# A change to a kernel

A Trainium2 kernel in Tile for eight cores. Each change is traced through the code before it is run; then its result is given, and at the end why.

## The inputs

The reference program's inputs, by name, type and shape, before any split over the cores:

~~~text
x: bfloat16 [4, 384, 64, 64]
L0_conv_ln_w: bfloat16 [384]
L0_conv_ln_b: bfloat16 [384]
L0_conv_in_proj_w: bfloat16 [1536, 384]
L0_conv_conv_w: bfloat16 [768, 1, 4]
L0_conv_conv_b: bfloat16 [768]
L0_conv_x_proj_w: bfloat16 [56, 768]
L0_conv_dt_w: bfloat16 [768, 24]
L0_conv_dt_b: bfloat16 [768]
L0_conv_A_log: bfloat16 [768, 16]
L0_conv_D: bfloat16 [768]
L0_conv_out_proj_w: bfloat16 [384, 768]
L1_conv_w_qkv: bfloat16 [1152, 384]
L1_conv_b_qkv: bfloat16 [1152]
L1_conv_w_proj: bfloat16 [384, 384]
L1_conv_b_proj: bfloat16 [384]
L1_conv_rel_bias: bfloat16 [12, 7, 7]
~~~

## The kernel

This version passes the check below. Parts that the changes do not touch are left out, as marked.

~~~python
from concourse import mybir
import concourse.bass as bass
from concourse.masks import make_identity
BF = mybir.dt.bfloat16
F32 = mybir.dt.float32
ALU = mybir.AluOpType
AF = mybir.ActivationFunctionType
AX = mybir.AxisListType
T = 512
NCH = 8
NS = 16
EPS = 1e-5
NEG = -1.0e30
# ... lines 14 to 25 left out
def kernel(tc, ins, outs):
    nc = tc.nc
    out = outs[0]
    V, S, G, PE = nc.vector, nc.scalar, nc.gpsimd, nc.tensor
    pid = nc.partition_id()
    half = pid % 2
# ... lines 32 to 39 left out
    dg_dram = [nc.dram_tensor(f"dg_dram{k}", [128, NS, 4, 128], BF) for k in range(2)]
    bias_dram = nc.dram_tensor("bias_dram", [64, 12 * 14 * 14], BF)
    v_dram = nc.dram_tensor("v_dram", [2660, 12 * 33], BF)
    with tc.sbuf_pool(name="const", bufs=1) as cp, tc.sbuf_pool(name="big", bufs=1) as bigp:
        ident = cp.tile([128, 128], BF, name="ident")
        make_identity(nc, ident[:])
        ones = cp.tile([128, 128], BF, name="ones")
        V.memset(ones[:], 1.0)
        mhalf = cp.tile([128, 4], F32, name="mhalf")
        V.memset(mhalf[:], -0.5)
        R = bigp.tile([128, 3, 70, 64], BF, name="R")
        Gs = cp.tile([128, 3, 384], F32, name="Gs")
        wqT = cp.tile([128, 3, 1152], BF, name="wqT")
        wpT = cp.tile([128, 3, 384], BF, name="wpT")
        bqkv = cp.tile([128, 9], F32, name="bqkv")
        bproj = cp.tile([128, 3], F32, name="bproj")
        WT = cp.tile([128, 3, 768], BF, name="WT")
        wbias = cp.tile([128, 6], F32, name="wbias")
        cwd = cp.tile([128, 3, 4, 128], BF, name="cwd")
        Dd = cp.tile([128, 3, 128], BF, name="Dd")
        An = cp.tile([128, 3, NS], F32, name="An")
        cb = cp.tile([128, 3], F32, name="cb")
        dtb = cp.tile([128, 3], F32, name="dtb")
        xpT = cp.tile([128, 3, 80], BF, name="xpT")
        dtT = cp.tile([24, 384], BF, name="dtT")
        opT = cp.tile([128, 3, 384], BF, name="opT")
        so1 = cp.tile([128, 3, 2], F32, name="so1")
        so2 = cp.tile([128, 3, 2], F32, name="so2")
        xsum = cp.tile([128, 3, NCH], F32, name="xsum")
# ... lines 69 to 204 stand in the diff
                return R[:, :, 3 + 8 * k : 11 + 8 * k, :].rearrange("p c a b -> p c (a b)")
            def f_g(k):
                g = p1.tile([128, 3, T], BF, tag="g", name="g")
                st[k]["g"] = g
                for ct in range(3):
                    V.tensor_scalar(out=g[:, ct, :], in0=rows(k)[:, ct, :], scalar1=so1[:, ct, 0:1],
                                    scalar2=so1[:, ct, 1:2], op0=ALU.mult, op1=ALU.add)
            def f_sq(k):
                sq = p1.tile([128, 3, T], BF, tag="sq", name="sq")
                st[k]["sq"] = sq
                S.activation(out=sq[:], in_=st[k]["g"][:], func=AF.Square)
            def f_stat(k):
                d = st[k]
                ps = psm.tile([128, 4, 2], F32, tag="m", name="ps_stat")
                d["ps_stat"] = ps
                for b in range(4):
                    for q, src in enumerate((d["g"], d["sq"])):
                        for ct in range(3):
                            PE.matmul(ps[:, b, q : q + 1], lhsT=src[:, ct, b * 128 : (b + 1) * 128], rhs=ones[:, 0:1],
                                      start=(ct == 0), stop=(ct == 2))
            def f_var(k):
                d = st[k]
                m = p2.tile([128, 4, 2], F32, tag="lnm", name="lnm")
                V.tensor_scalar(out=m[:], in0=d["ps_stat"][:], scalar1=1.0 / 384.0, scalar2=None, op0=ALU.mult)
                v = p2.tile([128, 4], F32, tag="lnv", name="lnv")
                V.scalar_tensor_tensor(out=v[:], in0=m[:, :, 0], scalar=-1.0, in1=m[:, :, 0], op0=ALU.mult, op1=ALU.mult)
                V.scalar_tensor_tensor(out=v[:], in0=m[:, :, 1], scalar=EPS, in1=v[:], op0=ALU.add, op1=ALU.add)
                d["lnv"] = v
            def f_pow(k):
# ... lines 234 to 240 left out
            def f_rbp(k):
# ... lines 242 to 245 left out
            def f_rb(k):
# ... lines 247 to 250 left out
            def f_xr(k):
# ... lines 252 to 261 left out
            def f_inp(k, i):
                ps = psm.tile([128, T], F32, tag="m", name="ps_in")
                st[k]["in", i] = ps
                for ct in range(3):
                    PE.matmul(ps[:], lhsT=WT[:, ct, i * 128 : (i + 1) * 128], rhs=st[k]["xr"][:, ct, :], start=(ct == 0),
                              stop=(ct == 2))
            def f_xb(k, i):
                S.activation(out=st[k]["xb"][:, i, 3 : T + 3], in_=st[k].pop(("in", i))[:], func=AF.Identity,
                             bias=wbias[:, i : i + 1])
            def f_conv(k, i):
                ps = psm.tile([128, T], F32, tag="m", name="ps_cv")
                st[k]["cv", i] = ps
                for kk in range(4):
                    PE.matmul(ps[:], lhsT=cwd[:, i, kk, :], rhs=st[k]["xb"][:, i, kk : kk + T], start=(kk == 0), stop=(kk == 3))
            def f_xc(k, i):
                d = st[k]
                if i == 0:
                    d["xc"] = p3.tile([128, 3, T], BF, tag="xc", name="xc")
                S.activation(out=d["xc"][:, i, :], in_=d.pop(("cv", i))[:], func=AF.Silu, bias=cb[:, i : i + 1])
            def f_zs(k, i):
                d = st[k]
                if i == 0:
                    d["zs"] = p3.tile([128, 3, T], BF, tag="zs", bufs=4, name="zs")
                S.activation(out=d["zs"][:, i, :], in_=d.pop(("in", 3 + i))[:], func=AF.Silu, bias=wbias[:, 3 + i : 4 + i])
            def f_xdp(k):
                ps = psm.tile([128, T], F32, tag="m", name="ps_xd")
                st[k]["ps_xd"] = ps
                for i in range(3):
                    PE.matmul(ps[0:80, :], lhsT=xpT[:, i, :], rhs=st[k]["xc"][:, i, :], start=(i == 0), stop=(i == 2))
            def f_xd(k):
                d = st[k]
                xd = p2.tile([80, T], BF, tag="xd", name="xd")
                d["xd"] = xd
                S.copy(out=xd[:], in_=d["ps_xd"][0:80, :])
            def f_xdx(k):
                with tc.collective(replica_groups=RG, shared_outs=[xd_dram[k][:, :, :]], sems=1) as c:
                    inc = c.remote_dma_broadcast_einops(xd_dram[k][:, :, :], st[k]["xd"][:], remote_sem=c.sems[0],
                                                        repeat="R p f -> S R p f")
                    c.wait_inc(c.sems[0], inc, acquire=[xd_dram[k][:, :, :]])
            def f_xdl(k):
                xdp = p1.tile([80, T], BF, tag="xdp", name="xdp")
                st[k]["xdp"] = xdp
                nc.sync.dma_start(out=xdp[:], in_=xd_dram[k][bass.ds(partner, 1)].rearrange("o p f -> (o p) f"))
            def f_xs(k):
                xs = p2.tile([80, T], BF, tag="xs", name="xs")
                st[k]["xs"] = xs
                V.tensor_tensor(out=xs[:], in0=st[k]["xd"][:], in1=st[k]["xdp"][:], op=ALU.add)
            def f_bc(k):
                xs = st[k]["xs"]
                nc.sync.dma_start(out=cc_dram[k][:, :], in_=xs[64:80, :])
                fl = dg_dram[k % 2][:, :, :, :].flatten()
                for q in range(4):
                    dst = bass.AP(tensor=fl.tensor, offset=fl.offset + q * 4 * 512,
                                  ap=[[512, 4], [128, 4], [NS * 512 + 1, 128], [1, 1]])
                    nc.sync.dma_start(out=dst, in_=xs[32 + 4 * q : 36 + 4 * q, :].rearrange("n (b t) -> n b t", b=4).unsqueeze(3),
                                      allow_slow_non_contiguous=True)
            def f_load(k, q):
# ... lines 319 to 322 left out
                Cb = p3.tile([128, 4, T], BF, tag="Cb", name="Cb")
                d["Cb", q] = Cb
                nc.sync.dma_start(out=Cb[:], in_=cc_dram[k][4 * q : 4 * q + 4, :].unsqueeze(0).to_broadcast([128, 4, T]))
            def f_dtp(k, i):
                ps = psm.tile([128, T], F32, tag="m", name="ps_dt")
                st[k]["dtp", i] = ps
                PE.matmul(ps[:], lhsT=dtT[:, i * 128 : (i + 1) * 128], rhs=st[k]["xs"][0:24, :], start=True, stop=True)
            def f_sp(k, i):
                d = st[k]
                if i == 0:
                    d["dt"] = p2.tile([128, 3, T], BF, tag="dt", name="dtt")
                S.activation(out=d["dt"][:, i, :], in_=d.pop(("dtp", i))[:], func=AF.Softplus, bias=dtb[:, i : i + 1])
            def f_u(k):
                d = st[k]
                u = p1.tile([128, 3, T], BF, tag="u", name="u")
                V.tensor_tensor(out=u[:], in0=d["dt"][:], in1=d["xc"][:], op=ALU.mult)
                d["u"] = u
            def f_utp(k, b):
                d = st[k]
                if b == 0:
                    d["uT"] = p2.tile([128, 4, 384], BF, tag="uT", name="uT")
                ps = psm.tile([128, 384], BF, tag="m", name="ps_u")
                d["utp", b] = ps
                for i in range(3):
                    PE.transpose(ps[:, i * 128 : (i + 1) * 128], d["u"][:, i, b * 128 : (b + 1) * 128], ident[:])
            def f_ut(k, b):
                d = st[k]
                S.copy(out=d["uT"][:, b, :], in_=d.pop(("utp", b))[:])
            def f_a0p(k):
                d = st[k]
                t = p1.tile([128, 3, NS], F32, tag="a0p", name="a0p")
                G.tensor_tensor(out=t[:], in0=An[:], in1=d["dt"][:, :, 0:1].to_broadcast([128, 3, NS]), op=ALU.mult)
                d["a0p"] = t
            def f_a0(k):
                d = st[k]
                t = p2.tile([128, 3, NS], F32, tag="a0", name="a0")
                S.activation(out=t[:], in_=d["a0p"][:], func=AF.Exp)
# ... lines 360 to 366 stand in the diff
                d = st[k]
                if i == 0:
                    d["yz"] = p1.tile([128, 3, T], BF, tag="yz", name="yz")
                V.tensor_tensor(out=d["yz"][:, i, :], in0=d["y"][i][:], in1=d["zs"][:, i, :], op=ALU.mult)
            def f_op(k, c):
                ps = psm.tile([128, T], F32, tag="m", name="ps_op")
                st[k]["op", c] = ps
                for i in range(3):
                    PE.matmul(ps[:], lhsT=opT[:, i, c * 128 : (c + 1) * 128], rhs=st[k]["yz"][:, i, :], start=(i == 0),
                              stop=(i == 2))
            def f_own(k, c):
                d = st[k]
                if c == 0:
                    d["own"] = p1.tile([128, 3, T], BF, tag="own", name="own")
                S.copy(out=d["own"][:, c, :], in_=d.pop(("op", c))[:])
            def f_pox(k):
                with tc.collective(replica_groups=RG, shared_outs=[po_dram[k][:, :, :, :]], sems=1) as c:
                    inc = c.remote_dma_broadcast_einops(po_dram[k][:, :, :, :], st[k]["own"][:], remote_sem=c.sems[0],
                                                        repeat="R p t f -> S R p t f")
                    c.wait_inc(c.sems[0], inc, acquire=[po_dram[k][:, :, :, :]])
            def f_pol(k):
                pt = p1.tile([128, 3, T], BF, tag="pt", name="pt")
                st[k]["pt"] = pt
                nc.sync.dma_start(out=pt[:], in_=po_dram[k][bass.ds(partner, 1)].rearrange("o p t f -> (o p) t f"))
            def f_resp(k, c):
                d = st[k]
# ... lines 393 to 397 left out
            def f_res(k, c):
                ps = st[k].pop(("rp", c))
                S.activation(out=rows(k)[:, c, :], in_=ps[:], func=AF.Identity, accum_out=xsum[:, c, k : k + 1])
                jk = p1.tile([128, T], BF, tag="jk", name="jk")
                S.activation(out=jk[:], in_=ps[:], func=AF.Square, accum_out=xsq[:, c, k : k + 1])
            dA, bps, hs, hCs = {}, {}, {}, {}
            def e_exp(j):
                k, n, i = j // 48, j % 48 // 3, j % 3
                t = p2.tile([128, T], BF, tag="dA", bufs=LA + 2, name="dA")
                S.activation(out=t[:], in_=st[k]["dt"][:, i, :], func=AF.Exp, scale=An[:, i, n : n + 1])
                dA[j] = t
            def e_b(j):
# ... lines 410 to 415 left out
                if k > 0:
                    PE.matmul(t[:, 0:1], lhsT=ident[:], rhs=d["ah", n // 4][:, i, n % 4 : n % 4 + 1], start=False, stop=True)
                bps[j] = t
            def e_scan(j):
                k, n, i = j // 48, j % 48 // 3, j % 3
                if i == 0:
                    hs[k, n] = p3.tile([128, 3, T], BF, tag="h", name="h")
                V.tensor_tensor_scan(out=hs[k, n][:, i, :], data0=dA.pop(j)[:], data1=bps.pop(j)[:], initial=0.0,
                                     op0=ALU.mult, op1=ALU.add)
            def e_hc(k, n):
                h = hs.pop((k, n))
                t = p3.tile([128, 3, T], BF, tag="hC", name="hC")
                G.tensor_tensor(out=t[:], in0=h[:],
                                in1=st[k]["Cb", n // 4][:, n % 4, :].unsqueeze(1).to_broadcast([128, 3, T]), op=ALU.mult)
                if k < NCH - 1:
                    G.tensor_copy(carry[:, :, n], h[:, :, T - 1])
                hCs[k, n] = t
            def e_y(k, n):
                d = st[k]
                if n == 0:
                    d["y"] = [psy.tile([128, T], F32, tag=f"y{i}", name=f"y{i}") for i in range(3)]
                    for i in range(3):
                        PE.matmul(d["y"][i][:], lhsT=Dd[:, i, :], rhs=d["xc"][:, i, :], start=True, stop=False)
                t = hCs.pop((k, n))
                for i in range(3):
                    PE.matmul(d["y"][i][:], lhsT=ident[:], rhs=t[:, i, :], start=False, stop=(n == NS - 1))
# ... lines 442 to 562 stand in the diff
                for qi in range(8):
# ... lines 564 to 580 stand in the diff
                        if s % 3 == 2:
# ... lines 582 to 596 stand in the diff
            p = NCH - 1
            for i in range(3):
                f_yz(p, i)
            for i in range(3):
                f_op(p, i)
                f_own(p, i)
            f_pox(p)
            f_pol(p)
            for i in range(3):
                f_resp(p, i)
                f_res(p, i)
        with (
            tc.sbuf_pool(name="a1", bufs=1) as a1,
            tc.sbuf_pool(name="a2", bufs=2) as a2,
            tc.sbuf_pool(name="a3", bufs=3) as a3,
            tc.psum_pool(name="pS", bufs=3) as pS,
            tc.psum_pool(name="pT", bufs=2) as pT,
            tc.psum_pool(name="pO", bufs=1) as pO,
            tc.psum_pool(name="pM", bufs=2) as pM,
        ):
            bm = a1.tile([128, 12, 196], BF, name="bm")
            for hf in range(2):
                nc.sync.dma_start(out=bm[64 * hf : 64 * hf + 64], in_=bias_dram[:, :].rearrange("p (h k) -> p h k", h=12))
            for c in range(3):
                G.tensor_copy(R[:, c, 0:3, :], R[:, c, 3:4, :].to_broadcast([128, 3, 64]))
                G.tensor_copy(R[:, c, 67:70, :], R[:, c, 66:67, :].to_broadcast([128, 3, 64]))
# ... lines 623 to 695 left out
            def tile_begin(ti):
# ... lines 697 to 713 left out
                for ab in range(2):
                    for j in range(2):
                        off = ((br * 8 + 7 * j) * 70 + cbk * 16 + 8 * ab) * VE
                        src = bass.AP(tensor=vflat.tensor, offset=vflat.offset + off,
# ... lines 718 to 720 left out
                ctx["nm", ti] = a2.tile([128, 12], F32, tag="nm", name="nm")
            def stage_a(ti, g):
                br, cbk = tiles[ti]
                nm = ctx["nm", ti]
# ... lines 725 to 730 left out
                    ps = pS.tile([128, 196], F32, tag="S", name="psS")
# ... lines 732 to 740 left out
                pt_ps = pT.tile([128, 4, 2, 128], BF, tag="pt", name="pt_ps")
# ... lines 742 to 782 left out
            def band_end(br):
# ... lines 784 to 792 left out
                ev = a2.tile([128, 8, 3, 512], BF, tag="ev", name="ev")
                with tc.collective(replica_groups=RG, shared_outs=[ev[:]], sems=1) as c:
                    inc = c.remote_dma_broadcast_einops(ev[:], fin[:], remote_sem=c.sems[0], repeat="R p t f -> S p R t f")
                    c.wait_inc(c.sems[0], inc, acquire=[ev[:]])
                for r in range(8):
                    r0 = (r % 2) * 32 + br * 8
# ... lines 799 to 819 left out
    def tile(self, shape, dtype, tag=None, name=None):
        return self.pool.tile(shape, dtype, tag=self.tag, name=name)
~~~

## The check

Each version is built for the chip and then run in the instruction-level simulator with its race detector on. The run must end, and the outputs must be finite and agree with the reference within bounds. A version can fail by a data race, a semaphore race, a deadlock, NaN or inf, wrong values, a read of memory that it has not written, or a refusal by the build. The simulator fills memory that was never written with NaN and refuses most reads of bytes that still belong to an earlier tile. Tile gives a tile its slot at its first write; tiles of one tag take their slots in the order in which the code first writes them, while other ready work may be reordered; a deadlock over slots is found when the kernel is built.

## Change 1, to the kernel above

~~~diff
--- before.py
+++ after.py
@@ -69,136 +69,161 @@
         xsq = cp.tile([128, 3, NCH], F32, name="xsq")
         carry = cp.tile([128, 3, NS], F32, name="carry")
         def finish_stats(sp, pp, mean_e2, so):
+            ps = pp.tile([128, 3, 2], F32, tag="misc", name="gst")
             for m in range(3):
-                ps = pp.tile([128, 512], F32, tag="misc", name="gst")
-                for k in range(3):
-                    PE.matmul(ps[:, 0:2], lhsT=Gs[:, k, m * 128 : (m + 1) * 128], rhs=mean_e2[:, k, :],
+                for k in range(3):
+                    PE.matmul(ps[:, m, :], lhsT=Gs[:, k, m * 128 : (m + 1) * 128], rhs=mean_e2[:, k, :],
                               start=(k == 0), stop=(k == 2))
-                g = sp.tile([128, 2], F32, tag="gstat", name="gstat")
-                V.tensor_copy(g[:], ps[:, 0:2])
-                v = sp.tile([128, 1], F32, tag="gvar", name="gvar")
-                V.tensor_tensor(out=v[:], in0=g[:, 0:1], in1=g[:, 0:1], op=ALU.mult)
-                V.tensor_tensor(out=v[:], in0=g[:, 1:2], in1=v[:], op=ALU.subtract)
-                V.tensor_scalar(out=v[:], in0=v[:], scalar1=EPS, scalar2=None, op0=ALU.add)
-                G.tensor_tensor(out=so[:, m, 0:1], in0=v[:], in1=mhalf[:, 0:1], op=ALU.pow)
-                V.scalar_tensor_tensor(out=so[:, m, 1:2], in0=g[:, 0:1], scalar=-1.0, in1=so[:, m, 0:1],
-                                       op0=ALU.mult, op1=ALU.mult)
+            g = sp.tile([128, 3, 2], F32, name="gstat")
+            V.tensor_copy(g[:], ps[:])
+            v = sp.tile([128, 3], F32, name="gvar")
+            V.scalar_tensor_tensor(out=v[:], in0=g[:, :, 0], scalar=-1.0, in1=g[:, :, 0], op0=ALU.mult, op1=ALU.mult)
+            V.scalar_tensor_tensor(out=v[:], in0=g[:, :, 1], scalar=EPS, in1=v[:], op0=ALU.add, op1=ALU.add)
+            G.tensor_tensor(out=so[:, :, 0], in0=v[:], in1=mhalf[:, 0:3], op=ALU.pow)
+            V.scalar_tensor_tensor(out=so[:, :, 1], in0=g[:, :, 0], scalar=-1.0, in1=so[:, :, 0], op0=ALU.mult, op1=ALU.mult)
         with tc.sbuf_pool(name="prep", bufs=1) as wp, tc.psum_pool(name="prepps", bufs=2) as pp:
+            wrow = wp.tile([128, 2, 3, 384], BF, name="wrow")
+            wsrc = ins["L0_conv_in_proj_w"].rearrange("(j hh t p) c -> hh p j t c", j=2, hh=2, p=128)
+            for j in range(2):
+                nc.sync.dma_start(out=wrow[:, j], in_=wsrc[bass.ds(half, 1), :, j].rearrange("o p t c -> (o p) t c"))
+            for ct, hf in ((0, 0), (1, 0), (0, 1), (2, 0), (1, 1), (2, 1)):
+                nc.sync.dma_start(
+                    out=R[:, ct, 3 + 32 * hf : 35 + 32 * hf, :],
+                    in_=x[0, ct * 128 : (ct + 1) * 128, 32 * hf : 32 * hf + 32, :],
+                )
             M = wp.tile([32, 384], F32, name="M")
-            G.memset(M[:], 1.0)
+            G.memset(M[:], (1.0 / 12.0) ** 0.5)
             G.affine_select(out=M[:], in_=M[:], pattern=[[1, 384]], compare_op=ALU.is_ge, fill=0.0, base=0,
                             channel_multiplier=-12)
             G.affine_select(out=M[:], in_=M[:], pattern=[[-1, 384]], compare_op=ALU.is_ge, fill=0.0, base=11,
                             channel_multiplier=12)
-            for k in range(3):
-                ps = pp.tile([128, 512], F32, tag="misc", name="psG")
-                PE.matmul(ps[:, 0:384], lhsT=M[:, k * 128 : (k + 1) * 128], rhs=M[:, :], start=True, stop=True)
-                V.tensor_scalar(out=Gs[:, k, :], in0=ps[:, 0:384], scalar1=1.0 / 12.0, scalar2=None, op0=ALU.mult)
-            wrow = wp.tile([128, 2, 3, 384], BF, name="wrow")
-            wsrc = ins["L0_conv_in_proj_w"].rearrange("(j hh t p) c -> hh p j t c", j=2, hh=2, p=128)
-            for j in range(2):
-                nc.sync.dma_start(out=wrow[:, j], in_=wsrc[bass.ds(half, 1), :, j].rearrange("o p t c -> (o p) t c"))
-            for ct in range(3):
-                for hf in range(2):
-                    nc.sync.dma_start(
-                        out=R[:, ct, 3 + 32 * hf : 35 + 32 * hf, :],
-                        in_=x[0, ct * 128 : (ct + 1) * 128, 32 * hf : 32 * hf + 32, :],
-                    )
             def vec3(name, src, n=3):
                 t = wp.tile([128, n], BF, name=name + "_bf")
                 nc.scalar.dma_start(out=t[:], in_=src.rearrange("(t p) -> p t", p=128))
                 return t
             lnw = vec3("lnw", ins["L0_conv_ln_w"])
+            lnwf = wp.tile([128, 3], F32, name="lnwf"); G.tensor_copy(lnwf[:], lnw[:])
             lnb = vec3("lnb", ins["L0_conv_ln_b"])
-            t = vec3("cb", ins["L0_conv_conv_b"]); V.tensor_copy(cb[:], t[:])
-            t = vec3("dtb", ins["L0_conv_dt_b"]); V.tensor_copy(dtb[:], t[:])
-            Dv = vec3("Dv", ins["L0_conv_D"])
-            Dvf = wp.tile([128, 3], F32, name="Dvf"); V.tensor_copy(Dvf[:], Dv[:])
-            t = vec3("bqkv", ins["L1_conv_b_qkv"], 9); V.tensor_copy(bqkv[:], t[:])
-            t = vec3("bproj", ins["L1_conv_b_proj"]); V.tensor_copy(bproj[:], t[:])
-            lnwf = wp.tile([128, 3], F32, name="lnwf"); V.tensor_copy(lnwf[:], lnw[:])
             cw = wp.tile([128, 3, 4], BF, name="cw")
             nc.scalar.dma_start(out=cw[:], in_=ins["L0_conv_conv_w"].rearrange("(t p) o k -> p t (o k)", p=128))
-            cwf = wp.tile([128, 3, 4], F32, name="cwf"); V.tensor_copy(cwf[:], cw[:])
+            cwf = wp.tile([128, 3, 4], F32, name="cwf"); G.tensor_copy(cwf[:], cw[:])
+            t = vec3("cb", ins["L0_conv_conv_b"]); G.tensor_copy(cb[:], t[:])
+            xprow = wp.tile([56, 384], BF, name="xprow")
+            nc.scalar.dma_start(out=xprow[:], in_=ins["L0_conv_x_proj_w"][:, :])
+            dtrow = wp.tile([128, 3, 24], BF, name="dtrow")
+            nc.scalar.dma_start(out=dtrow[:], in_=ins["L0_conv_dt_w"].rearrange("(t p) r -> p t r", p=128))
+            t = vec3("dtb", ins["L0_conv_dt_b"]); G.tensor_copy(dtb[:], t[:])
             al = wp.tile([128, 3, NS], BF, name="al")
             nc.scalar.dma_start(out=al[:], in_=ins["L0_conv_A_log"].rearrange("(t p) n -> p t n", p=128))
-            S.activation(out=An[:], in_=al[:], func=AF.Exp)
-            V.tensor_scalar(out=An[:], in0=An[:], scalar1=-1.0, scalar2=None, op0=ALU.mult)
-            WTr = wp.tile([128, 3, 768], BF, name="WTr")
-            for k in range(3):
-                ps = pp.tile([128, 768], BF, tag="tr", name="psT")
-                for i in range(6):
-                    PE.transpose(ps[:, i * 128 : (i + 1) * 128], wrow[:, i // 3, i % 3, k * 128 : (k + 1) * 128], ident[:])
-                S.copy(out=WTr[:, k, :], in_=ps[:])
-                V.tensor_scalar(out=WT[:, k, :], in0=ps[:], scalar1=lnwf[:, k : k + 1], scalar2=None, op0=ALU.mult)
-            psb = pp.tile([128, 512], F32, tag="misc", name="psb")
-            for i in range(6):
-                for k in range(3):
-                    PE.matmul(psb[:, i : i + 1], lhsT=WTr[:, k, i * 128 : (i + 1) * 128], rhs=lnb[:, k : k + 1],
-                              start=(k == 0), stop=(k == 2))
-            V.tensor_copy(wbias[:], psb[:, 0:6])
-            for hf in range(2):
-                ps = pp.tile([128, 512], F32, tag="misc", name="pscm")
-                for k in range(3):
-                    PE.matmul(ps[:, 0:384], lhsT=ones[:], rhs=WT[:, k, hf * 384 : (hf + 1) * 384],
-                              start=(k == 0), stop=(k == 2))
-                cm = wp.tile([128, 384], F32, tag="cm", name="cm")
-                V.tensor_copy(cm[:], ps[:, 0:384])
-                for k in range(3):
-                    V.scalar_tensor_tensor(out=WT[:, k, hf * 384 : (hf + 1) * 384], in0=cm[:], scalar=-1.0 / 384.0,
-                                           in1=WT[:, k, hf * 384 : (hf + 1) * 384], op0=ALU.mult, op1=ALU.add)
-            for dt in range(3):
-                for k in range(4):
-                    V.tensor_scalar(out=cwd[:, dt, k, :], in0=ident[:], scalar1=cwf[:, dt, k : k + 1], scalar2=None,
-                                    op0=ALU.mult)
-                V.tensor_scalar(out=Dd[:, dt, :], in0=ident[:], scalar1=Dvf[:, dt : dt + 1], scalar2=None, op0=ALU.mult)
-            xprow = wp.tile([56, 384], BF, name="xprow")
-            nc.scalar.dma_start(out=xprow[:], in_=ins["L0_conv_x_proj_w"][:, :])
-            V.memset(xpT[:], 0.0)
-            ps = pp.tile([128, 768], BF, tag="tr", name="psT2")
-            for dt in range(3):
-                PE.transpose(ps[:, dt * 64 : dt * 64 + 56], xprow[:, dt * 128 : (dt + 1) * 128], ident[0:56, 0:56])
-            for dt in range(3):
-                V.tensor_copy(xpT[:, dt, 0:24], ps[:, dt * 64 : dt * 64 + 24])
-                V.tensor_copy(xpT[:, dt, 32:48], ps[:, dt * 64 + 24 : dt * 64 + 40])
-                V.tensor_copy(xpT[:, dt, 64:80], ps[:, dt * 64 + 40 : dt * 64 + 56])
-            dtrow = wp.tile([128, 3, 24], BF, name="dtrow")
-            nc.scalar.dma_start(out=dtrow[:], in_=ins["L0_conv_dt_w"].rearrange("(t p) r -> p t r", p=128))
-            ps = pp.tile([128, 768], BF, tag="tr", name="psT3")
-            for dt in range(3):
-                PE.transpose(ps[0:24, dt * 128 : (dt + 1) * 128], dtrow[:, dt, :], ident[:])
-            V.tensor_copy(dtT[:], ps[0:24, 0:384])
+            Dv = vec3("Dv", ins["L0_conv_D"])
+            Dvf = wp.tile([128, 3], F32, name="Dvf"); G.tensor_copy(Dvf[:], Dv[:])
+            t = vec3("bqkv", ins["L1_conv_b_qkv"], 9); G.tensor_copy(bqkv[:], t[:])
+            t = vec3("bproj", ins["L1_conv_b_proj"]); G.tensor_copy(bproj[:], t[:])
+            zt = wp.tile([128, 2048], BF, name="zt")
+            G.memset(zt[:], 0.0)
+            for par in range(2):
+                for q in range(4):
+                    nc.sync.dma_start(out=dg_dram[par][:, 4 * q : 4 * q + 4].rearrange("p n b t -> p (n b t)"), in_=zt[:])
+            negt = wp.tile([64, 12 * 14 * 14], BF, name="negt")
+            G.memset(negt[:], NEG)
+            nc.sync.dma_start(out=bias_dram[:, :], in_=negt[:])
             me1 = wp.tile([128, 3, 2], F32, name="me1")
-            acc = wp.tile([128, 2, 2], F32, name="acc")
-            for ct in range(3):
-                if ct == 1:
-                    for hf in range(2):
-                        xs = R[:, ct, 3 + 32 * hf : 35 + 32 * hf, :]
-                        jk = wp.tile([128, 2048], BF, tag="jk", bufs=2, name="jk")
-                        S.activation(out=jk[:], in_=xs, func=AF.Identity, accum_out=acc[:, 0, hf : hf + 1])
-                        jk = wp.tile([128, 2048], BF, tag="jk", bufs=2, name="jk")
-                        S.activation(out=jk[:], in_=xs, func=AF.Square, accum_out=acc[:, 1, hf : hf + 1])
-                    V.tensor_reduce(out=me1[:, ct, :], in_=acc[:], axis=AX.X, op=ALU.add)
-                    V.tensor_scalar(out=me1[:, ct, :], in0=me1[:, ct, :], scalar1=1.0 / 4096.0, scalar2=None, op0=ALU.mult)
-                    continue
-                st = wp.tile([128, 8, 6], F32, tag="bst", bufs=2, name="bst")
-                for q in range(8):
-                    V.bn_stats(out=st[:, q, :], in_=R[:, ct, 3 + q * 8 : 11 + q * 8, :].rearrange("p a b -> p (a b)"))
-                mv = wp.tile([128, 2], F32, tag="mv", name="mv")
-                V.bn_aggr(out=mv[:], in_=st[:])
-                V.tensor_copy(me1[:, ct, 0:1], mv[:, 0:1])
+            acc = wp.tile([128, 2, 3], F32, name="acc")
+            me2a = wp.tile([128, 2], F32, name="me2a")
+            def bn(ct, st, q):
+                V.bn_stats(out=st[:, q, :], in_=R[:, ct, 3 + q * 8 : 11 + q * 8, :].rearrange("p a b -> p (a b)"))
+            def bn_end(ct, st, n, frac):
+                mv = wp.tile([128, 2], F32, tag="mv", bufs=2, name="mv")
+                V.bn_aggr(out=mv[:], in_=st[:, 0:n])
                 V.scalar_tensor_tensor(out=me1[:, ct, 1:2], in0=mv[:, 0:1], scalar=mv[:, 0:1], in1=mv[:, 1:2],
                                        op0=ALU.mult, op1=ALU.add)
-            finish_stats(wp, pp, me1, so1)
+                V.tensor_copy(me1[:, ct, 0:1], mv[:, 0:1])
+            def act_stats(ct, r0, r1, slot):
+                xs = R[:, ct, 3 + r0 : 3 + r1, :]
+                for q, f in enumerate((AF.Identity, AF.Square)):
+                    jk = wp.tile([128, 2048], BF, tag="jk", bufs=2, name="jk")
+                    S.activation(out=jk[:, 0 : (r1 - r0) * 64], in_=xs, func=f, accum_out=acc[:, q, slot : slot + 1])
+            with tc.manual_schedule(engines={mybir.EngineType.DVE, mybir.EngineType.Activation, mybir.EngineType.Pool}):
+                st0 = wp.tile([128, 8, 6], F32, name="st0")
+                st2 = wp.tile([128, 8, 6], F32, name="st2")
+                for k in range(3):
+                    ps = pp.tile([128, 512], F32, tag="misc", name="psG")
+                    PE.matmul(ps[:, 0:384], lhsT=M[:, k * 128 : (k + 1) * 128], rhs=M[:, :], start=True, stop=True)
+                    S.copy(out=Gs[:, k, :], in_=ps[:, 0:384])
+                WTr = wp.tile([128, 3, 768], BF, name="WTr")
+                for k in range(3):
+                    ps = pp.tile([128, 768], BF, tag="tr", name="psT")
+                    for i in range(6):
+                        PE.transpose(ps[:, i * 128 : (i + 1) * 128], wrow[:, i // 3, i % 3, k * 128 : (k + 1) * 128], ident[:])
+                    S.copy(out=WTr[:, k, :], in_=ps[:])
+                    V.tensor_scalar(out=WT[:, k, :], in0=ps[:], scalar1=lnwf[:, k : k + 1], scalar2=None, op0=ALU.mult)
+                for q in range(4):
+                    bn(0, st0, q)
+                for hf in range(2):
+                    ps = pp.tile([128, 512], F32, tag="misc", name="pscm")
+                    for k in range(3):
+                        PE.matmul(ps[:, 0:384], lhsT=ones[:], rhs=WT[:, k, hf * 384 : (hf + 1) * 384],
+                                  start=(k == 0), stop=(k == 2))
+                    cm = wp.tile([128, 384], F32, tag="cm", bufs=2, name="cm")
+                    S.activation(out=cm[:], in_=ps[:, 0:384], func=AF.Copy, scale=-1.0 / 384.0)
+                    for k in range(3):
+                        G.tensor_tensor(out=WT[:, k, hf * 384 : (hf + 1) * 384], in0=cm[:],
+                                        in1=WT[:, k, hf * 384 : (hf + 1) * 384], op=ALU.add)
+                act_stats(1, 0, 32, 0)
+                for dt in range(3):
+                    for k in range(4):
+                        G.tensor_scalar(out=cwd[:, dt, k, :], in0=ident[:], scalar1=cwf[:, dt, k : k + 1], scalar2=None,
+                                        op0=ALU.mult)
+                    G.tensor_scalar(out=Dd[:, dt, :], in0=ident[:], scalar1=Dvf[:, dt : dt + 1], scalar2=None, op0=ALU.mult)
+                for q in range(4, 8):
+                    bn(0, st0, q)
+                bn_end(0, st0, 8, 1.0)
+                V.memset(xpT[:], 0.0)
+                psb = pp.tile([128, 512], F32, tag="misc", name="psb")
+                for i in range(6):
+                    for k in range(3):
+                        PE.matmul(psb[:, i : i + 1], lhsT=WTr[:, k, i * 128 : (i + 1) * 128], rhs=lnb[:, k : k + 1],
+                                  start=(k == 0), stop=(k == 2))
+                V.tensor_copy(wbias[:], psb[:, 0:6])
+                ps = pp.tile([128, 768], BF, tag="tr", name="psT2")
+                for dt in range(3):
+                    PE.transpose(ps[:, dt * 64 : dt * 64 + 56], xprow[:, dt * 128 : (dt + 1) * 128], ident[0:56, 0:56])
+                pv = ps[:, 0:192].rearrange("p (t c) -> p t c", t=3)
+                V.tensor_copy(xpT[:, :, 0:24], pv[:, :, 0:24])
+                V.tensor_copy(xpT[:, :, 32:48], pv[:, :, 24:40])
+                V.tensor_copy(xpT[:, :, 64:80], pv[:, :, 40:56])
+                for q in range(4):
+                    bn(2, st2, q)
+                ps = pp.tile([128, 768], BF, tag="tr", name="psT3")
+                for dt in range(3):
+                    PE.transpose(ps[0:24, dt * 128 : (dt + 1) * 128], dtrow[:, dt, :], ident[:])
+                V.tensor_copy(dtT[:], ps[0:24, 0:384])
+                S.activation(out=An[:], in_=al[:], func=AF.Exp)
+                G.tensor_scalar(out=An[:], in0=An[:], scalar1=-1.0, scalar2=None, op0=ALU.mult)
+                act_stats(1, 32, 64, 1)
+                act_stats(2, 48, 64, 2)
+                for q in range(4, 6):
+                    bn(2, st2, q)
+                mv = wp.tile([128, 2], F32, tag="mv", bufs=2, name="mv")
+                V.bn_aggr(out=mv[:], in_=st2[:, 0:6])
+                V.scalar_tensor_tensor(out=me2a[:, 1:2], in0=mv[:, 0:1], scalar=mv[:, 0:1], in1=mv[:, 1:2],
+                                       op0=ALU.mult, op1=ALU.add)
+                V.tensor_copy(me2a[:, 0:1], mv[:, 0:1])
+                V.tensor_scalar(out=me2a[:], in0=me2a[:], scalar1=0.75, scalar2=None, op0=ALU.mult)
+                V.tensor_tensor(out=me1[:, 1, :], in0=acc[:, :, 0], in1=acc[:, :, 1], op=ALU.add)
+                V.tensor_scalar(out=me1[:, 1, :], in0=me1[:, 1, :], scalar1=1.0 / 4096.0, scalar2=None, op0=ALU.mult)
+                V.scalar_tensor_tensor(out=me1[:, 2, :], in0=acc[:, :, 2], scalar=1.0 / 4096.0, in1=me2a[:],
+                                       op0=ALU.mult, op1=ALU.add)
+                finish_stats(wp, pp, me1, so1)
         LA, LB = 16, 2
         NJ = NCH * 48
         with (
-            tc.sbuf_pool(name="m1", bufs=1) as p1,
-            tc.sbuf_pool(name="m2", bufs=2) as p2,
-            tc.sbuf_pool(name="m3", bufs=3) as p3,
-            tc.psum_pool(name="psy", bufs=1) as psy,
-            tc.psum_pool(name="psb", bufs=3) as psbp,
-            tc.psum_pool(name="psm", bufs=2) as psm,
+            tc.sbuf_pool(name="m1", bufs=1, reuse_waits="tile") as p1,
+            tc.sbuf_pool(name="m2", bufs=2, reuse_waits="tile") as p2,
+            tc.sbuf_pool(name="m3", bufs=3, reuse_waits="tile") as p3,
+            tc.psum_pool(name="psy", bufs=1, reuse_waits="tile") as psy,
+            tc.psum_pool(name="psb", bufs=3, reuse_waits="tile") as psbp,
+            tc.psum_pool(name="psm", bufs=2, reuse_waits="tile") as psm,
         ):
             st = [dict() for _ in range(NCH)]
             def rows(k):
@@ -360,7 +385,7 @@
                 d["a0"] = t
             def f_ah(k, q):
                 d = st[k]
-                t = p2.tile([128, 3, 4], BF, tag="ah", name="ah")
+                t = p3.tile([128, 3, 4], BF, tag="ah", name="ah")
                 G.tensor_tensor(out=t[:], in0=d["a0"][:, :, 4 * q : 4 * q + 4], in1=carry[:, :, 4 * q : 4 * q + 4], op=ALU.mult)
                 d["ah", q] = t
             def f_yz(k, i):
@@ -442,121 +467,114 @@
             ev = {}
             def at(slot, f, *args):
                 ev.setdefault(slot, []).append((f, args))
-            for k in range(NCH):
+            bursts = []
+            def place_pre1(b0, p):
+                at(b0 + 0, f_g, p)
+                at(b0 + 1, f_sq, p)
+                at(b0 + 4, f_stat, p)
+                at(b0 + 7, f_var, p)
+                at(b0 + 8, f_pow, p)
+                at(b0 + 13, f_rbp, p)
+                at(b0 + 14, f_rb, p)
+                at(b0 + 15, f_xr, p)
+                for i in range(3):
+                    at(b0 + 16 + i, f_inp, p, i)
+                    at(b0 + 17 + i, f_xb, p, i)
+                    at(b0 + 23 + i, f_conv, p, i)
+                    at(b0 + 24 + i, f_xc, p, i)
+                    at(b0 + 26 + i, f_inp, p, 3 + i)
+                    at(b0 + 27 + i, f_zs, p, i)
+                at(b0 + 30, f_xdp, p)
+                at(b0 + 31, f_xd, p)
+                at(b0 + 33, f_xdx, p)
+            def place_pre2(b0, p):
+                at(b0 + 19, f_dtp, p, 0)
+                at(b0 + 19, f_dtp, p, 1)
+                at(b0 + 20, f_sp, p, 0)
+                at(b0 + 20, f_sp, p, 1)
+                at(b0 + 22, f_dtp, p, 2)
+                at(b0 + 23, f_sp, p, 2)
+                at(b0 + 26, f_u, p)
+                at(b0 + 27, f_a0p, p)
+                at(b0 + 31, f_a0, p)
+                for b in range(4):
+                    at(b0 + 32 + b, f_utp, p, b)
+                    at(b0 + 33 + b, f_ut, p, b)
+                bursts.append((b0 + 20, b0 + 30))
+            at(0, f_g, 1)
+            at(0, f_sq, 1)
+            at(1, f_stat, 1)
+            at(2, f_var, 1)
+            at(2, f_pow, 1)
+            at(4, f_rbp, 1)
+            at(4, f_rb, 1)
+            at(5, f_xr, 1)
+            for i in range(3):
+                at(6 + i, f_inp, 1, i)
+                at(7 + i, f_xb, 1, i)
+                at(9 + i, f_conv, 1, i)
+                at(10 + i, f_xc, 1, i)
+                at(13 + i, f_inp, 1, 3 + i)
+                at(14 + i, f_zs, 1, i)
+            bursts.append((10, 17))
+            at(12, f_xdp, 1)
+            at(13, f_xd, 1)
+            at(14, f_xdx, 1)
+            at(21, f_xdl, 1)
+            at(25, f_xs, 1)
+            at(26, f_bc, 1)
+            place_pre1(8, 2)
+            place_pre2(8, 1)
+            for k in range(1, NCH):
                 b0 = 48 * k
-                if k > 0:
-                    p = k - 1
-                    for i in range(3):
-                        at(b0 + 6 + i, f_yz, p, i)
-                        at(b0 + 10 + i, f_op, p, i)
-                        at(b0 + 12 + i, f_own, p, i)
-                        at(b0 + 38 + i, f_resp, p, i)
-                        at(b0 + 39 + i, f_res, p, i)
-                    at(b0 + 17, f_pox, p)
-                    at(b0 + 33, f_pol, p)
+                p = k - 1
+                for i in range(3):
+                    at(b0 + 6 + i, f_yz, p, i)
+                    at(b0 + 10 + i, f_op, p, i)
+                    at(b0 + 12 + i, f_own, p, i)
+                    at(b0 + 36 + 3 * i, f_resp, p, i)
+                    at(b0 + 37 + 3 * i, f_res, p, i)
+                at(b0 + 17, f_pox, p)
+                at(b0 + 32, f_pol, p)
                 if k + 1 < NCH:
                     p = k + 1
-                    at(b0 + 0, f_xdl, p)
-                    at(b0 + 5, f_xs, p)
-                    at(b0 + 6, f_bc, p)
-                    at(b0 + 19, f_dtp, p, 0)
-                    at(b0 + 19, f_dtp, p, 1)
-                    at(b0 + 20, f_sp, p, 0)
-                    at(b0 + 20, f_sp, p, 1)
-                    at(b0 + 22, f_dtp, p, 2)
-                    at(b0 + 23, f_sp, p, 2)
-                    at(b0 + 26, f_u, p)
-                    at(b0 + 27, f_a0p, p)
-                    at(b0 + 32, f_a0, p)
-                    for b in range(4):
-                        at(b0 + 32 + b, f_utp, p, b)
-                        at(b0 + 33 + b, f_ut, p, b)
-                    for q in range(4):
-                        at(b0 + 48 + 12 * q - 4, f_ah, p, q)
+                    at(b0 + 2, f_xdl, p)
+                    at(b0 + 6, f_xs, p)
+                    at(b0 + 7, f_bc, p)
+                    place_pre2(b0, p)
                 if k + 2 < NCH:
-                    p = k + 2
-                    at(b0 + 0, f_g, p)
-                    at(b0 + 1, f_sq, p)
-                    at(b0 + 4, f_stat, p)
-                    at(b0 + 7, f_var, p)
-                    at(b0 + 8, f_pow, p)
-                    at(b0 + 13, f_rbp, p)
-                    at(b0 + 14, f_rb, p)
-                    at(b0 + 15, f_xr, p)
-                    for i in range(3):
-                        at(b0 + 16 + i, f_inp, p, i)
-                        at(b0 + 17 + i, f_xb, p, i)
-                        at(b0 + 23 + i, f_conv, p, i)
-                        at(b0 + 24 + i, f_xc, p, i)
-                        at(b0 + 26 + i, f_inp, p, 3 + i)
-                        at(b0 + 27 + i, f_zs, p, i)
-                    at(b0 + 30, f_xdp, p)
-                    at(b0 + 31, f_xd, p)
-                    at(b0 + 33, f_xdx, p)
+                    place_pre1(b0, k + 2)
+            for k in range(1, NCH):
+                for q in range(4):
+                    at(48 * k + 12 * q - (5 if k == 1 and q == 0 else 9), f_ah, k, q)
             for k in range(NCH):
                 for q in range(4):
                     at(48 * k + 12 * q - 16, f_load, k, q)
-            def pre1(k):
-                for f in (f_g, f_sq, f_stat, f_var, f_pow, f_rbp, f_rb, f_xr):
-                    f(k)
-                for i in range(3):
-                    f_inp(k, i)
-                    f_xb(k, i)
-                for i in range(3):
-                    f_conv(k, i)
-                    f_xc(k, i)
-                f_xdp(k)
-                f_xd(k)
-                f_xdx(k)
-                for i in range(3):
-                    f_inp(k, 3 + i)
-                    f_zs(k, i)
-            pre1(0)
-            zt = p3.tile([128, 4, T], BF, tag="Cb", name="zt")
-            G.memset(zt[:], 0.0)
-            for par in range(2):
-                for q in range(4):
-                    nc.scalar.dma_start(out=dg_dram[par][:, 4 * q : 4 * q + 4].rearrange("p n b t -> p n (b t)"), in_=zt[:])
             stg = {}
-            for nm, src, pool, tag in (
-                ("op", ins["L0_conv_out_proj_w"], p1, "own"),
-                ("q", ins["L1_conv_w_qkv"][0:384], p1, "pt"),
-                ("k", ins["L1_conv_w_qkv"][384:768], p1, "yz"),
-                ("v", ins["L1_conv_w_qkv"][768:1152], p3, "hC"),
-                ("p", ins["L1_conv_w_proj"], p3, "hC"),
+            def f_wl(nm, src):
+                t = p1.tile([128, 3, 384], BF, tag="stg", name="stg")
+                nc.sync.dma_start(out=t[:], in_=src.rearrange("(t p) c -> p t c", p=128))
+                stg[nm] = t
+            def f_wt(nm, k):
+                ps = psm.tile([128, 384], BF, tag="m", name="ps_w")
+                stg[nm, k] = ps
+                for i in range(3):
+                    PE.transpose(ps[:, i * 128 : (i + 1) * 128], stg[nm][:, i, k * 128 : (k + 1) * 128], ident[:])
+            def f_wc(nm, k, dst):
+                S.copy(out=dst, in_=stg.pop((nm, k))[:])
+            wqkv = ins["L1_conv_w_qkv"]
+            for nm, src, dst, s0 in (
+                ("op", ins["L0_conv_out_proj_w"], lambda k: opT[:, k, :], 34),
+                ("q", wqkv[0:384], lambda k: wqT[:, k, 0:384], 48 + 40),
+                ("k", wqkv[384:768], lambda k: wqT[:, k, 384:768], 96 + 40),
+                ("v", wqkv[768:1152], lambda k: wqT[:, k, 768:1152], 144 + 40),
+                ("p", ins["L1_conv_w_proj"], lambda k: wpT[:, k, :], 192 + 40),
             ):
-                t = pool.tile([128, 3, T], BF, tag=tag, name="stg_" + nm)
-                nc.scalar.dma_start(out=t[:, :, 0:384], in_=src.rearrange("(t p) c -> p t c", p=128))
-                stg[nm] = t
-            f_xdl(0)
-            f_xs(0)
-            f_bc(0)
-            for i in range(3):
-                f_dtp(0, i)
-                f_sp(0, i)
-            f_u(0)
-            for b in range(4):
-                f_utp(0, b)
-                f_ut(0, b)
-            pre1(1)
-            for nm, dst in (
-                ("op", lambda k: opT[:, k, :]),
-                ("q", lambda k: wqT[:, k, 0:384]),
-                ("k", lambda k: wqT[:, k, 384:768]),
-                ("v", lambda k: wqT[:, k, 768:1152]),
-                ("p", lambda k: wpT[:, k, :]),
-            ):
-                for k in range(3):
-                    ps = psm.tile([128, 384], BF, tag="m", name="ps_w")
-                    for i in range(3):
-                        PE.transpose(ps[:, i * 128 : (i + 1) * 128], stg[nm][:, i, k * 128 : (k + 1) * 128], ident[:])
-                    V.tensor_copy(dst(k), ps[:])
+                at(s0, f_wl, nm, src)
+                for k in range(3):
+                    at(s0 + 8 + k, f_wt, nm, k)
+                    at(s0 + 9 + k, f_wc, nm, k, dst(k))
             ROW = 12 * 14 * 14
-            def f_neg():
-                t = p3.tile([64, ROW // 2], BF, tag="Cb", name="negt")
-                G.memset(t[:], NEG)
-                for hf in range(2):
-                    nc.scalar.dma_start(out=bias_dram[:, hf * (ROW // 2) : (hf + 1) * (ROW // 2)], in_=t[:])
             def f_bias(hd):
                 flat = bias_dram[:, :].flatten()
                 rb = ins["L1_conv_rel_bias"]
@@ -564,17 +582,56 @@
                     off = qi * (8 * ROW + 14) + hd * 196
                     dst = bass.AP(tensor=flat.tensor, offset=flat.offset + off, ap=[[ROW + 1, 8], [14, 7], [1, 7]])
                     nc.sync.dma_start(out=dst, in_=rb[hd].unsqueeze(0).to_broadcast([8, 7, 7]))
-            f_neg()
             for hd in range(12):
                 at(48 * 2 + 9 + 12 * hd, f_bias, hd)
-            slots = sorted(s for s in ev if s < -LA)
-            for s in slots:
-                for f, args in ev[s]:
-                    f(*args)
+            warm = p1.tile([128, 1], F32, name="warm")
+            def preload(func):
+                S.activation(out=warm[:], in_=mhalf[:, 0:1], func=func)
+            with tc.manual_schedule():
+                f_g(0)
+                f_sq(0)
+                preload(AF.Silu)
+                for f in (f_stat, f_var, f_pow, f_rbp, f_rb, f_xr):
+                    f(0)
+                for i in range(3):
+                    f_inp(0, i)
+                    f_xb(0, i)
+                for i in range(3):
+                    f_conv(0, i)
+                    f_xc(0, i)
+                f_xdp(0)
+                f_xd(0)
+                f_xdx(0)
+                for i in range(3):
+                    f_inp(0, 3 + i)
+                    f_zs(0, i)
+                preload(AF.Softplus)
+                f_xdl(0)
+                f_xs(0)
+                for i in range(3):
+                    f_dtp(0, i)
+                    f_sp(0, i)
+                f_bc(0)
+                preload(AF.Exp)
+                f_u(0)
+                for b in range(4):
+                    f_utp(0, b)
+                    f_ut(0, b)
+            bursts.sort()
+            lead, level, prev, cur = {}, 2.0, 0, 2.0
+            for q, (b_on, b_off) in enumerate(bursts):
+                top = min(float(LA), level + (b_on - prev))
+                for r in range(prev, b_on):
+                    lead[r] = level + (top - level) * (r + 1 - prev) / (b_on - prev)
+                for r in range(b_on, b_off):
+                    lead[r] = -1
+                level, prev = top - (b_off - b_on), b_off
+            for r in range(prev, NJ):
+                lead[r] = min(float(LA), level + 0.3 * (r - prev))
             done = 0
             with tc.manual_schedule():
-                for s in range(-LA, NJ):
-                    if 0 <= s + LB < NJ and s + LB >= 0:
+                for s in range(min(ev), NJ):
+                    if 0 <= s + LB < NJ:
                         e_b(s + LB)
                     if s >= 0:
                         e_scan(s)
@@ -582,15 +639,13 @@
                             e_hc(s // 48, s % 48 // 3)
                     for k in range(NCH):
                         for n in range(NS):
-                            if s == 48 * k + max(3 * n + 6, 9) and s < NJ:
+                            if s == 48 * k + max(3 * n + 6, 9):
                                 e_y(k, n)
                     for f, args in ev.get(s, ()):
                         f(*args)
-                    r = s % 48
-                    if not (20 <= r < 30 and 0 <= s < 48 * (NCH - 1)):
-                        while done < min(s + LA + 1, NJ):
-                            e_exp(done)
-                            done += 1
+                    while done <= min(s + int(lead.get(s + 1, 2) if s < 0 else lead[s]), NJ - 1):
+                        e_exp(done)
+                        done += 1
             for n in range(NS):
                 if (NCH - 1, n) in hCs:
                     e_y(NCH - 1, n)
~~~

### Trace

1. Inventory, in diff order.
 - `finish_stats`: one PSUM tile `gst` [128,3,2] replaces three; `gstat`/`gvar` are batched.
 - Prep loads: `wrow` and R loads move first, with a new R order. M is scaled by sqrt(1/12). Casts move to G.
 - `zt` and `negt` fills move into prep, on sync.
 - Prep compute: `manual_schedule` on DVE, Activation and Pool. Statistics for ct=2 are split; `acc` becomes [128,2,3]; `me2a` is new.
 - Main pools: `reuse_waits="tile"`.
 - `ah`: two slots become three.
 - Events: chunk 1 is prepared in slots 0 to 44; `f_ah` moves earlier; weights go through tag `stg`.
 - Tail: `warm`, a manual preamble, `lead`/`bursts`, loop start `min(ev)`.

2. `finish_stats`. Could `start=(k == 0)` for m=1 spoil m=0 in the same bank? The Trainium skill says that flag clears status bits over the bank, not data. The three matmuls of m=0 have all been issued before m=1 starts, so nothing further accumulates there. The algebra: v = -mean², then (E2+EPS)+v, then pow -0.5 with `mhalf[:, 0:3]` from a four-wide tile; the shift is -mean·scale. Same formula as before.

3. M and Gs. MᵀM now has entries sqrt(1/12)² = 1/12 inside a group of 12 and 0 elsewhere. `S.copy` therefore needs no scale.

4. Statistics. ct=0: eight `bn` blocks of 512 cover 4096. ct=1: `acc` slots 0 and 1 cover rows 0-32 and 32-64; their sum over 4096 gives mean and E2. ct=2: q=0..5 cover rows 0-48; `bn_aggr` of `st2[:, 0:6]` times 0.75, plus slot 2 (rows 48-64) over 4096. That is 48/64 and 16/64, so the weights are right. Slot 2 of `acc` is written by `act_stats(2, 48, 64, 2)` before its read. `me1` is fully written before `finish_stats`.

5. WT. `cm` = ps·(-1/384) with `AF.Copy`; G adds it to WT. All G operands are in SBUF; the PSUM reader is S, so Pool's lack of PSUM access is respected. The matmuls for half hf read WT before G rewrites it. `wbias` uses `WTr`, which is not rewritten. `xpT`: `pv` has a 64-column stride, reading 0-24, 24-40 and 40-56, all transposed; columns 56-64 are unread. The memset precedes the copies.

6. Slots in prep. Tag `misc` runs psG×3, pscm×2, psb, gst; `tr` runs psT×3, psT2, psT3. Consumers on the three ordered engines appear in the same order, each tile's before the third tile ahead is needed. No cycle. Banks: 2+2.

7. DRAM fills. `zt` is 2048 = 4·4·128 elements per partition, two buffers by four q, so all of `dg_dram` is zeroed before `f_bc(0)`. `negt` fills 64·2352 before `f_bias` at slot 105. Both are ordinary tile-traced DMAs on known DRAM tensors.

8. `lead`. Bursts sorted: (10,17), (28,38), (68,78), up to (308,318). First: top = 2+10 = 12. At s=9 exps run through 21, and slot 16 needs only 16. Level 5; then top 16 at s=27, exps through 43, and slot 37 needs 37. Level 6; slot 38 gives int(6.33)=6, through 44. Later gaps of 30 again reach 16 and fall to 6. Starting side: s=-2 emits exp 0, s=-1 emits through 2, and scan 0 comes after. Live `dA` after scan s is at most 16 of 18 slots. Every scan finds its `dA`, so no KeyError or cycle. Exp 48 is first emitted from slot 38 on, and `dt` of chunk 1 is complete at 31; later chunks at the earliest at 48k+32 against 48k+23.

9. `ah` and carry. `f_ah(k,q)` at 48k+12q-9 reads carry written by `e_hc(k-1,4q+3)` at 48(k-1)+12q+11, 28 slots before; `e_hc(k,4q)` overwrites it at 48k+12q+2, 11 after. `a0` for chunk 1 is at 39, `ah` at 43, first `e_b(48)` at 46. In steady state `a0` is at 48k-17 against -9. Three `ah` slots: the tile three back is last read at 12q-27.

10. Tag `m`, two slots, chunk 0 hand run. Slot 9: inp2 live, conv0 allocated, then xb2. Slot 12: xc2, xdp, stat: two live. Slot 13: `f_inp(1,3)` comes before `f_xd(1)`, a third tile. Is this a cycle? PE waits for the release of xdp; `f_xd` on S needs only `f_xdp`, already issued on PE, and the S work ahead of it needs no later matmul. It releases. Slots 14 and 15: zs frees before each inp, stat held until `f_var` at 15; V's scan 15 needs `e_b(15)`, issued at 13 ahead of these events. Slots 27-45: xb2 precedes both dtp; conv0 with dtp2; then utp, wt with ut, wc: never three.

11. Middle trip, offsets of 48k. 12: own0 before op2. 13: own1 before rbp. 19: dtp0, dtp1 precede xb2, a third tile; again xb2 needs only inp2 already issued, so PE's wait ends. 23-29 alternate. 36: resp0 with utp3, then ut3. 39 and 42 stand alone. Weights at offsets 0-3 finish before stat at 4.

12. Other tags. `uT`(k+1) is written from 48k+33; `uT`(k-1) was last used by e_b at 48k-3. `xc` three slots, `stg` one: load 34, transposes 42-44, next load 88. opT is done at 45, first `f_op` at 58. `hC`: live at most three. PSUM is 3+3+2 banks. `psb`: e_b(s+2), s+1 and s, three. `f_bc(k+1)` at 48k+7 rewrites `dg_dram` after `f_load(k-1,3)` at 48k-28. Final `e_y` for n=14 and 15 run after the loop.

13. `f_load(0,0)` sets `min(ev)` = -16, after the preamble's `f_bc(0)`. `warm` is written by S alone and reads an initialised `mhalf`. Collectives keep one tensor per k; each core sends before waiting, in the same order.

14. Not decidable here: `reuse_waits="tile"`, and the left-out `f_xr`/`f_rb` bodies.

15. Weighing: no fault emerged. The riskiest access is the third `m` tile at slot 13 (a possible slot deadlock), closed by `f_xd` reading only `ps_xd`, issued earlier on PE. The forecast is a pass, with the residue on the pool option.

Verdict before the run: it passes the check (chance of passing: 77 in 100).

### Result

The version passed the check.

## Why change 1 passed

A near version read memory that it had not written, or went out of bounds:

~~~text
concourse.bass_interp.WorkerFailure: Worker process crashed during simulation: 1 (exit code 1), 2 (exit code 1), 3 (exit code 1), 4 (exit code 1), 5 (exit code 1), 6 (exit code 1), 7 (exit code 1), 8 (exit code 1)
Worker 1 raised RuntimeError: Attempt to read data for sbuf tensor uT_1274 (id: 202) accessed memory that's uninitialized
(The other workers' errors are in this exception's `raised`, and on stderr.)
~~~

From that version to this one:

~~~diff
--- before.py
+++ after.py
@@ -524,6 +524,6 @@
             at(25, f_xs, 1)
             at(26, f_bc, 1)
-            place_pre1(10, 2)
-            place_pre2(10, 1)
+            place_pre1(8, 2)
+            place_pre2(8, 1)
             for k in range(1, NCH):
                 b0 = 48 * k
~~~

The margin that decides is the fill of chunk 1's `uT`. `place_pre2(8, 1)` puts `f_utp(1,b)` at slots 40 to 43 and `f_ut(1,b)` at 41 to 44. The slot loop issues `e_b(s + LB)` before it runs that slot's events, so with `LB = 2`, `e_b(48)`, the first product of chunk 1, is issued at s = 46. All four blocks of `uT` are written by slot 44, two slots earlier.

With `place_pre2(10, 1)` the last `at(b0 + 33 + b, f_ut, p, b)` lands at slot 46. There `e_b(48)` comes first in code order and `f_ut(1,3)` after it. Blocks 0 to 2, at 43 to 45, are in time; block 3 is the only one not yet written. That fits "Attempt to read data for sbuf tensor uT_1274 ... uninitialized". The body of `e_b` is left out; the message supplies that `uT` is read before it is filled.

The deciding rule comes from the code and the message: a reader issued before its writer gains no dependency on it. Later chunks are safe by more: `f_ut(k+1,3)` is at 48k+36, against `e_b` at 48k+46.

On a chip. No chip run of this version is shown, and a pass in the simulator leaves that open.

The trace in hindsight. The forecast was right, but the decisive order was never tested. Step 9 put "first `e_b(48)` at 46" beside `a0` and `ah` only; steps 10 and 12 treated `utp` and `uT` for slot reuse, not for the last fill at 44 against the read at 46.

Step 8 is false in "Later gaps of 30": from 78 to 116, and between later bursts, the gap is 38; 30 is only 38 to 68. The lead still caps at 16.

Step 14 left `reuse_waits="tile"` and the unseen bodies open; the run settles that they cause no failure in this check. Step 12's three `psb` tiles rest partly on the left-out `e_b` body.

To carry over. When preparation of a first chunk moves into numbered slots, compare each buffer's last write slot with the first read slot, counting the lookahead and which of the two is issued first within a slot.
